# A change to a kernel

A Trainium2 kernel in Tile for eight cores. Each change is traced through the code before it is run; then its result is given, and at the end why.

## The inputs

From the reference program:

~~~python
kernel_name = 'mk_flamingo_gated_d1_seqx_r8_923132'
~~~

The reference program's inputs, by name, type and shape, before any split over the cores:

~~~text
x: bfloat16 [32, 64, 512]
ctx_4096: bfloat16 [32, 64, 512]
mask_1x1xSxS2_ff0: bfloat16 [1, 1, 64, 64]
g_xattn: bfloat16 [1]
g_ffn: bfloat16 [1]
L0_xattn_Wq: bfloat16 [4096, 512]
L0_xattn_Wk: bfloat16 [1024, 512]
L0_xattn_Wv: bfloat16 [1024, 512]
L0_xattn_Wo: bfloat16 [512, 4096]
L0_xattn_q_norm_w: bfloat16 [128]
L0_xattn_k_norm_w: bfloat16 [128]
L0_ffn_gate_w: bfloat16 [16, 512]
L0_ffn_w_gate_up: bfloat16 [16, 256, 512]
L0_ffn_w_down: bfloat16 [16, 512, 128]
L0_ffn_shared_w_gate_up: bfloat16 [1024, 512]
L0_ffn_shared_w_down: bfloat16 [512, 512]
~~~

## The kernel

This version passes the check below.

~~~python
from concourse import mybir
from concourse.masks import make_identity
import concourse.bass as bass
BF = mybir.dt.bfloat16
F32 = mybir.dt.float32
FH = mybir.dt.float16
ALU = mybir.AluOpType
ACT = mybir.ActivationFunctionType
AX = mybir.AxisListType
PSUM = bass.MemoryType.PSUM
def input_shard_spec():
    C = ("core_a", "core_b", "hbm")
    return {
        "x": (C, None, None),
        "ctx_4096": (C, None, None),
        "L0_xattn_Wq": (C, None),
        "L0_xattn_Wo": (None, C),
        "L0_ffn_w_gate_up": (C, None, None),
        "L0_ffn_w_down": (C, None, None),
        "L0_ffn_shared_w_gate_up": (C, None),
        "L0_ffn_shared_w_down": (C, None),
    }
def kernel(tc, ins, outs):
    nc = tc.nc
    out = outs[0]
    x, ctx = ins["x"], ins["ctx_4096"]
    Wq, Wk, Wv, Wo = (ins["L0_xattn_" + n] for n in ("Wq", "Wk", "Wv", "Wo"))
    GU, DN = ins["L0_ffn_w_gate_up"], ins["L0_ffn_w_down"]
    SGU, SD, GW = ins["L0_ffn_shared_w_gate_up"], ins["L0_ffn_shared_w_down"], ins["L0_ffn_gate_w"]
    mask = ins["mask_1x1xSxS2_ff0"]
    groups = [list(range(8))]
    NG = 8
    with (
        tc.sbuf_pool(name="per", bufs=1) as per,
        tc.sbuf_pool(name="wk", bufs=2) as wk,
        tc.tile_pool(name="psA", bufs=2, space=PSUM) as psA,
        tc.tile_pool(name="psB", bufs=1, space=PSUM) as psB,
    ):
        early_cm = tc.sbuf_pool(name="early", bufs=1)
        early = early_cm.__enter__()
        ctx_n = early.tile([128, 2, 512], BF, name="ctx_n")
        x_n = per.tile([128, 2, 512], BF, name="x_n")
        wq_n = early.tile([128, 4, 512], BF, name="wq_n")
        wk_n = early.tile([128, 8, 512], BF, name="wk_n")
        wv_n = early.tile([128, 8, 512], BF, name="wv_n")
        wo_n = early.tile([128, 4, 512], BF, name="wo_n")
        gu_n = early.tile([128, 4, 512], BF, name="gu_n")
        dn_n = early.tile([128, 2, 4, 128], BF, name="dn_n")
        sgu_n = early.tile([128, 512], BF, name="sgu_n")
        sd_n = early.tile([64, 512], BF, name="sd_n")
        gw_n = early.tile([16, 512], BF, name="gw_n")
        maskt = per.tile([128, 64], BF, name="maskt")
        nw = per.tile([128, 2], BF, name="nw")
        gts = per.tile([128, 2], BF, name="gts")
        ctx_r = ctx[:, :, :].rearrange("(t b) s d -> (b s) t d", b=2)
        x_r = x[:, :, :].rearrange("(t b) s d -> (b s) t d", b=2)
        wk_r = Wk[:, :].rearrange("(a p) f -> p a f", p=128)
        wv_r = Wv[:, :].rearrange("(a p) f -> p a f", p=128)
        nc.sync.dma_start(out=ctx_n[:], in_=ctx_r)
        nc.scalar.dma_start(out=wk_n[:, 0:4, :], in_=wk_r[:, 0:4, :])
        nc.sync.dma_start(out=wq_n[:], in_=Wq[:, :].rearrange("(a p) f -> p a f", p=128))
        nc.scalar.dma_start(out=wk_n[:, 4:8, :], in_=wk_r[:, 4:8, :])
        nc.sync.dma_start(out=x_n[:], in_=x_r)
        nc.sync.dma_start(out=wv_n[:, 0:4, :], in_=wv_r[:, 0:4, :])
        nc.sync.dma_start(out=wv_n[:, 4:8, :], in_=wv_r[:, 4:8, :])
        mask2 = mask[:, :, :, :].rearrange("a b q k -> (a b q) k")
        nc.sync.dma_start(out=maskt[0:64, :], in_=mask2)
        nc.sync.dma_start(out=maskt[64:128, :], in_=mask2)
        nc.sync.dma_start(out=wo_n[:], in_=Wo[:, :].rearrange("(a p) f -> p a f", p=128))
        nc.sync.dma_start(out=gu_n[:], in_=GU[:, :, :].rearrange("e (a p) f -> p (e a) f", p=128))
        nc.sync.dma_start(out=dn_n[:], in_=DN[:, :, :].rearrange("e (a p) f -> p e a f", p=128))
        nc.sync.dma_start(out=sgu_n[:], in_=SGU[:, :])
        nc.sync.dma_start(out=sd_n[:], in_=SD[:, :])
        nc.sync.dma_start(out=gw_n[:], in_=GW[:, :])
        with nc.allow_non_contiguous_dma(reason="tiny"):
            nc.sync.dma_start(out=nw[:, 0:1], in_=ins["L0_xattn_q_norm_w"][:].unsqueeze(1))
            nc.sync.dma_start(out=nw[:, 1:2], in_=ins["L0_xattn_k_norm_w"][:].unsqueeze(1))
            nc.sync.dma_start(out=gts[:, 0:1], in_=ins["g_xattn"][:].unsqueeze(0).broadcast_to([128, 1]))
            nc.sync.dma_start(out=gts[:, 1:2], in_=ins["g_ffn"][:].unsqueeze(0).broadcast_to([128, 1]))
        ident = per.tile([128, 128], BF, name="ident")
        make_identity(nc, ident[:])
        identh = per.tile([128, 128], FH, name="identh")
        nc.vector.tensor_copy(out=identh[:], in_=ident[:])
        ones1 = per.tile([128, 1], BF, name="ones1")
        nc.vector.memset(ones1[:], 1.0)
        mhalf = per.tile([128, 8], F32, name="mhalf")
        nc.vector.memset(mhalf[:], -0.5)
        sel = per.tile([16, 16, 128], FH, name="sel")
        nc.vector.tensor_copy(out=sel[:], in_=ident[0:16, 0:16].unsqueeze(2).broadcast_to([16, 16, 128]))
        iota = per.tile([128, 16], F32, name="iota")
        nc.gpsimd.iota(iota[:], [[1, 16]], base=0, channel_multiplier=0, allow_small_or_imprecise_dtypes=True)
        ptz = []
        for i in range(2):
            z = per.tile([128, 2, 4, 128], FH, name=f"ptz{i}")
            nc.gpsimd.memset(z[:], 0.0)
            ptz.append(z)
        flip = [0]
        rot = [0]
        def big(shape, dt, name):
            rot[0] = (rot[0] + 1) % 5
            if rot[0] < 2:
                return psA.tile(shape, dt, name=name, tag="big")
            return psB.tile(shape, dt, name=name, tag=("op", "sp", "pt")[rot[0] - 2])
        def evac(out_ap, in_ap, eng=None):
            if eng is None:
                flip[0] ^= 1
                eng = "v" if flip[0] else "s"
            if eng == "v":
                nc.vector.tensor_copy(out=out_ap, in_=in_ap)
            else:
                nc.scalar.copy(out=out_ap, in_=in_ap)
        def trans(dst, src, nblk, n=128, p=128, tag="tr"):
            pass
        def transpose_rows(nat, T, na, rows=128, eng=None, dt=BF):
            idn = ident if dt == BF else identh
            step = max(1, min(na, 2))
            for a0 in range(0, na, step):
                ps = big([128, step, 4, rows], dt, "ps_tr")
                for a in range(step):
                    for kb in range(4):
                        nc.tensor.transpose(ps[:, a, kb, :], nat(a0 + a)[:, kb * 128:(kb + 1) * 128], idn[0:rows, 0:rows])
                evac(T[:, :, a0 * rows:(a0 + step) * rows].rearrange("p k (a f) -> p a k f", f=rows), ps[:], eng)
        wq_t = early.tile([128, 4, 512], BF, name="wq_t")
        wo_t = early.tile([128, 4, 512], BF, name="wo_t")
        gu_t = per.tile([128, 4, 512], BF, name="gu_t")
        m_t = per.tile([128, 1792], BF, name="m_t")
        wq_all = per.tile([128, 8, 4, 512], BF, name="wq_all")
        wo_all = per.tile([128, 8, 4, 512], BF, name="wo_all")
        wkT = early.tile([128, 4, 1024], BF, name="wkT")
        wvT = early.tile([128, 4, 1024], BF, name="wvT")
        ctxT = early.tile([128, 4, 256], BF, name="ctxT")
        xT = per.tile([128, 4, 256], FH, name="xT")
        gT = per.tile([128, 4, 16], BF, name="gT")
        transpose_rows(lambda a: ctx_n[:, a, :], ctxT, 2)
        transpose_rows(lambda a: wk_n[:, a, :], wkT[:, :, 0:512], 4)
        transpose_rows(lambda a: wq_n[:, a, :], wq_t, 4)
        def gather(cc, dst, src, sem):
            return cc.remote_dma_broadcast_einops(dst, src, remote_sem=sem, repeat="R p f -> S p R f")
        def prep_wo():
            for h0 in range(0, 4, 2):
                ps = big([128, 2, 4, 128], BF, "ps_wo")
                for h in range(2):
                    for a in range(4):
                        nc.tensor.transpose(ps[:, h, a, :], wo_n[:, a, (h0 + h) * 128:(h0 + h + 1) * 128], ident[:])
                evac(wo_t[:, h0:h0 + 2, :], ps[:].rearrange("p h a f -> p h (a f)"))
        with tc.collective(replica_groups=groups, shared_outs=[wq_all[:], wo_all[:]], sems=2) as cc:
            inc0 = gather(cc, wq_all[:].rearrange("p r k f -> p r (k f)"), wq_t[:].rearrange("p k f -> p (k f)"), cc.sems[0])
            prep_wo()
            inc1 = gather(cc, wo_all[:].rearrange("p r k f -> p r (k f)"), wo_t[:].rearrange("p k f -> p (k f)"), cc.sems[1])
            cc.wait_inc(cc.sems[0], inc0, acquire=[wq_all[:]])
            cc.wait_inc(cc.sems[1], inc1, acquire=[wo_all[:]])
        def prep_ffn():
            transpose_rows(lambda a: gu_n[:, a, :], gu_t, 4)
            transpose_rows(lambda a: sgu_n[:], m_t[:, 0:512].rearrange("p (k f) -> p k f", k=4), 1)
            ps = big([128, 4, 64], BF, "ps_sd")
            for kb in range(4):
                nc.tensor.transpose(ps[:, kb, :], sd_n[:, kb * 128:(kb + 1) * 128], ident[0:64, 0:64])
            evac(m_t[:, 512:768].rearrange("p (k f) -> p k f", k=4), ps[:])
            ps = big([128, 8, 128], BF, "ps_dn")
            for e in range(2):
                for a in range(4):
                    nc.tensor.transpose(ps[:, e * 4 + a, :], dn_n[:, e, a, :], ident[:])
            evac(m_t[:, 768:1792].rearrange("p (a f) -> p a f", a=8), ps[:])
        ps = big([128, 4, 16], BF, "ps_g")
        for kb in range(4):
            nc.tensor.transpose(ps[:, kb, :], gw_n[:, kb * 128:(kb + 1) * 128], ident[0:16, 0:16])
        evac(gT[:], ps[:])
        def layernorm(src, dst, lo=None):
            st = wk.tile([128, 6], F32, name="st")
            mv = wk.tile([128, 2], F32, name="mv")
            rs = wk.tile([128, 1], F32, name="rs")
            nc.vector.bn_stats(out=st[:], in_=src)
            nc.vector.bn_aggr(out=mv[:], in_=st[:])
            nc.vector.tensor_scalar(out=rs[:], in0=mv[:, 1:2], scalar1=1e-5, scalar2=None, op0=ALU.add)
            nc.gpsimd.tensor_tensor(out=rs[:], in0=rs[:], in1=mhalf[:, 0:1], op=ALU.pow)
            nc.vector.tensor_scalar(out=dst, in0=src, scalar1=mv[:, 0:1], scalar2=rs[:], op0=ALU.subtract, op1=ALU.mult)
            if lo is not None:
                f = wk.tile([128, 512], F32, name="lnf")
                nc.vector.tensor_scalar(out=f[:], in0=src, scalar1=mv[:, 0:1], scalar2=rs[:], op0=ALU.subtract, op1=ALU.mult)
                nc.gpsimd.tensor_tensor(out=lo, in0=f[:], in1=dst, op=ALU.subtract)
        xh = per.tile([128, 2, 512], FH, name="xh")
        for t in range(2):
            layernorm(x_n[:, t, :], xh[:, t, :])
        transpose_rows(lambda a: xh[:, a, :], xT, 2, dt=FH)
        wqk = per.tile([128, 1], F32, name="wqk")
        nc.vector.tensor_tensor(out=wqk[:], in0=nw[:, 0:1], in1=nw[:, 1:2], op=ALU.mult)
        kT = per.tile([128, 8, 256], FH, name="kT")
        v_sb = per.tile([128, 2, 1024], FH, name="v_sb")
        kh = early.tile([128, 2, 1024], FH, name="kh")
        ksq = early.tile([128, 2, 1024], F32, name="ksq")
        kss = early.tile([128, 2, 8], F32, name="kss")
        krs = early.tile([128, 2, 8], F32, name="krs")
        for half in range(2):
            if half == 1:
                transpose_rows(lambda a: wk_n[:, 4 + a, :], wkT[:, :, 512:1024], 4)
            for t in range(2):
                hs = slice(half * 512, half * 512 + 512)
                kp = big([128, 512], F32, "kp")
                for kb in range(4):
                    nc.tensor.matmul(kp[:], ctxT[:, kb, t * 128:(t + 1) * 128], wkT[:, kb, hs], start=kb == 0, stop=kb == 3)
                nc.scalar.activation(out=ksq[:, t, hs], in_=kp[:], func=ACT.Square)
                gs = slice(half * 4, half * 4 + 4)
                nc.vector.tensor_reduce(out=kss[:, t, gs], in_=ksq[:, t, hs].rearrange("p (g f) -> p g f", f=128), axis=AX.X, op=ALU.add)
                nc.vector.tensor_scalar(out=krs[:, t, gs], in0=kss[:, t, gs], scalar1=1.0 / 128, scalar2=1e-5, op0=ALU.mult, op1=ALU.add)
                nc.gpsimd.tensor_tensor(out=krs[:, t, gs], in0=krs[:, t, gs], in1=mhalf[:, 0:4], op=ALU.pow)
                nc.vector.tensor_tensor(
                    out=kh[:, t, hs].rearrange("p (g f) -> p g f", f=128),
                    in0=kp[:].rearrange("p (g f) -> p g f", f=128),
                    in1=krs[:, t, gs].unsqueeze(2).broadcast_to([128, 4, 128]), op=ALU.mult)
                ps = big([128, 4, 128], FH, "ps_k")
                for g in range(4):
                    nc.tensor.transpose(ps[:, g, :], kh[:, t, (half * 4 + g) * 128:(half * 4 + g + 1) * 128], identh[:])
                nc.vector.tensor_scalar(out=kT[:, gs, t * 128:(t + 1) * 128], in0=ps[:], scalar1=wqk[:], scalar2=None, op0=ALU.mult)
        transpose_rows(lambda a: wv_n[:, a, :], wvT, 8)
        for half in range(2):
            for t in range(2):
                hs = slice(half * 512, half * 512 + 512)
                vp = big([128, 512], F32, "vp")
                for kb in range(4):
                    nc.tensor.matmul(vp[:], ctxT[:, kb, t * 128:(t + 1) * 128], wvT[:, kb, hs], start=kb == 0, stop=kb == 3)
                evac(v_sb[:, t, hs], vp[:])
        prep_ffn()
        early_cm.__exit__(None, None, None)
        late_cm = tc.tile_pool(name="late", bufs=1, reuse_waits="tile")
        late = late_cm.__enter__()
        gu_all = late.tile([128, 8, 4, 512], BF, name="gu_all")
        m_all = late.tile([128, 8, 1792], BF, name="m_all")
        with tc.collective(replica_groups=groups, shared_outs=[gu_all[:], m_all[:]], sems=2, stream="ffn") as cc:
            inc2 = gather(cc, gu_all[:].rearrange("p r k f -> p r (k f)"), gu_t[:].rearrange("p k f -> p (k f)"), cc.sems[0])
            inc3 = gather(cc, m_all[:], m_t[:], cc.sems[1])
            cc.wait_inc(cc.sems[0], inc2, acquire=[gu_all[:]])
            cc.wait_inc(cc.sems[1], inc3, acquire=[m_all[:]])
        oT = per.tile([128, 32, 256], FH, name="oT")
        at = [psB.tile([128, 512], F32, name=f"at{t}", tag=f"acc{t}") for t in range(2)]
        for g in range(NG):
            q_sb = wk.tile([128, 4, 4, 64], FH, name="q_sb")
            q2 = wk.tile([128, 4, 4, 64], BF, name="q2")
            for hp in range(2):
                qp = psA.tile([128, 2, 256], F32, name="qp", tag="big")
                for j in range(2):
                    h = hp * 2 + j
                    for kb in range(4):
                        nc.tensor.matmul(qp[:, j, :], wq_all[:, g, kb, h * 128:(h + 1) * 128], xT[:, kb, :], start=kb == 0, stop=kb == 3)
                qv = qp[:].rearrange("p j (b s) -> p j b s", s=64)
                (nc.scalar.copy if hp else nc.vector.tensor_copy)(out=q_sb[:, :, hp * 2:hp * 2 + 2, :].rearrange("p b j s -> p j b s"), in_=qv)
                nc.scalar.activation(out=q2[:, :, hp * 2:hp * 2 + 2, :].rearrange("p b j s -> p j b s"), in_=qv, func=ACT.Square)
            ssq = psB.tile([128, 8], F32, name="ssq", tag="ssq")
            sp = psB.tile([128, 8, 64], F32, name="sp", tag="sp")
            for hp in range(2):
                for b in range(4):
                    i = hp * 4 + b
                    nc.tensor.matmul(ssq[:, i:i + 1], q2[:, b, hp * 2:hp * 2 + 2, :].rearrange("p j s -> p (j s)"), ones1[:], start=True, stop=True)
            for hp in range(2):
                for b in range(4):
                    i = hp * 4 + b
                    nc.tensor.matmul(sp[:, i, :], q_sb[:, b, hp * 2:hp * 2 + 2, :].rearrange("p j s -> p (j s)"), kT[:, g, b * 64:(b + 1) * 64], start=True, stop=True)
            rq = wk.tile([128, 8], F32, name="rq")
            nc.vector.tensor_scalar(out=rq[:], in0=ssq[:], scalar1=128e-5, scalar2=None, op0=ALU.add)
            nc.gpsimd.tensor_tensor(out=rq[:], in0=rq[:], in1=mhalf[:], op=ALU.pow)
            t1 = wk.tile([128, 8, 64], F32, name="t1")
            nc.vector.tensor_tensor(out=t1[:], in0=sp[:], in1=rq[:].unsqueeze(2).broadcast_to([128, 8, 64]), op=ALU.mult)
            nc.gpsimd.tensor_tensor(out=t1[:], in0=t1[:], in1=maskt[:].unsqueeze(1).broadcast_to([128, 8, 64]), op=ALU.add)
            nm = wk.tile([128, 8], F32, name="nm")
            nc.vector.tensor_reduce(out=nm[:], in_=t1[:], axis=AX.X, op=ALU.max)
            ex = wk.tile([128, 8, 64], FH, name="ex")
            nc.gpsimd.tensor_tensor(out=t1[:], in0=t1[:], in1=nm[:].unsqueeze(2).broadcast_to([128, 8, 64]), op=ALU.subtract)
            nc.scalar.activation(out=ex[:], in_=t1[:], func=ACT.Exp)
            sm = wk.tile([128, 8], F32, name="sm")
            nc.vector.tensor_reduce(out=sm[:], in_=ex[:], axis=AX.X, op=ALU.add)
            nc.vector.reciprocal(out=sm[:], in_=sm[:])
            pr = wk.tile([128, 2, 4, 64], FH, name="pr")
            nc.vector.tensor_tensor(out=pr[:].rearrange("p h b k -> p (h b) k"), in0=ex[:], in1=sm[:].unsqueeze(2).broadcast_to([128, 8, 64]), op=ALU.mult)
            pt = psB.tile([128, 2, 2, 128], FH, name="pt", tag="pt")
            for t in range(2):
                for hp in range(2):
                    nc.tensor.transpose(pt[:, t, hp, :], pr[:, hp, 2 * t:2 * t + 2, :].rearrange("p b k -> p (b k)"), identh[:])
            z = ptz[g % 2]
            for half in range(2):
                pp = slice(half * 64, half * 64 + 64)
                (nc.vector.tensor_copy if half else nc.scalar.copy)(
                    out=z[pp, :, :, pp],
                    in_=pt[pp].rearrange("p t hp (j s) -> p t (hp j) s", s=64))
            for t in range(2):
                op_ = psB.tile([128, 4, 128], F32, name="op_", tag="op")
                nc.tensor.matmul(op_[:].rearrange("p h s -> p (h s)"), v_sb[:, t, g * 128:(g + 1) * 128], z[:, t, :, :].rearrange("p h s -> p (h s)"), start=True, stop=True)
                nc.scalar.copy(out=oT[:, g * 4:g * 4 + 4, t * 128:(t + 1) * 128], in_=op_[:])
            for t in range(2):
                for h in range(4):
                    hd = g * 4 + h
                    nc.tensor.matmul(at[t][:], oT[:, hd, t * 128:(t + 1) * 128], wo_all[:, g, h, :], start=hd == 0, stop=hd == 31)
        tg = per.tile([128, 2], F32, name="tg")
        nc.scalar.activation(out=tg[:], in_=gts[:], func=ACT.Tanh)
        x1 = late.tile([128, 2, 512], F32, name="x1")
        x2h = late.tile([128, 2, 512], FH, name="x2h")
        x2T = late.tile([128, 4, 256], FH, name="x2T")
        x2l = late.tile([128, 2, 512], FH, name="x2l")
        x2lT = late.tile([128, 4, 256], FH, name="x2lT")
        cT = late.tile([16, 256], FH, name="cT")
        for t in range(2):
            nc.vector.scalar_tensor_tensor(out=x1[:, t, :], in0=at[t][:], scalar=tg[:, 0:1], in1=x_n[:, t, :], op0=ALU.mult, op1=ALU.add)
            layernorm(x1[:, t, :], x2h[:, t, :], x2l[:, t, :])
            ps = big([128, 4, 128], FH, "ps_x2")
            for kb in range(4):
                nc.tensor.transpose(ps[:, kb, :], x2h[:, t, kb * 128:(kb + 1) * 128], identh[:])
            evac(x2T[:, :, t * 128:(t + 1) * 128], ps[:])
        for t in range(2):
            ps = big([128, 4, 128], FH, "ps_x2")
            for kb in range(4):
                nc.tensor.transpose(ps[:, kb, :], x2l[:, t, kb * 128:(kb + 1) * 128], identh[:])
            evac(x2lT[:, :, t * 128:(t + 1) * 128], ps[:])
            lp = psB.tile([128, 16], F32, name="lp", tag="ssq")
            for part in range(2):
                for kb in range(4):
                    nc.tensor.matmul(lp[:], (x2T, x2lT)[part][:, kb, t * 128:(t + 1) * 128], gT[:, kb, :], start=part + kb == 0, stop=part + kb == 4)
            lg = wk.tile([128, 16], F32, name="lg")
            nc.vector.tensor_copy(out=lg[:], in_=lp[:])
            mx = wk.tile([128, 8], F32, name="mx")
            ix = wk.tile([128, 8], mybir.dt.uint32, name="ix")
            ixf = wk.tile([128, 2], F32, name="ixf")
            nc.vector.max(out=mx[:], in_=lg[:])
            nc.vector.max_index(out=ix[:], in_max=mx[:], in_values=lg[:])
            nc.vector.tensor_copy(out=ixf[:], in_=ix[:, 0:2])
            dd = wk.tile([128, 1], F32, name="dd")
            nc.vector.tensor_tensor(out=dd[:], in0=mx[:, 0:1], in1=mx[:, 1:2], op=ALU.subtract)
            nc.scalar.activation(out=dd[:], in_=dd[:], func=ACT.Tanh, scale=0.5)
            w12 = wk.tile([128, 2], F32, name="w12")
            nc.vector.tensor_scalar(out=w12[:, 0:1], in0=dd[:], scalar1=0.5, scalar2=0.5, op0=ALU.mult, op1=ALU.add)
            nc.vector.tensor_scalar(out=w12[:, 1:2], in0=dd[:], scalar1=-0.5, scalar2=0.5, op0=ALU.mult, op1=ALU.add)
            c1 = wk.tile([128, 16], F32, name="c1")
            c2 = wk.tile([128, 16], F32, name="c2")
            cb = wk.tile([128, 16], FH, name="cb")
            nc.vector.tensor_scalar(out=c1[:], in0=iota[:], scalar1=ixf[:, 0:1], scalar2=w12[:, 0:1], op0=ALU.is_equal, op1=ALU.mult)
            nc.vector.tensor_scalar(out=c2[:], in0=iota[:], scalar1=ixf[:, 1:2], scalar2=w12[:, 1:2], op0=ALU.is_equal, op1=ALU.mult)
            nc.vector.tensor_tensor(out=cb[:], in0=c1[:], in1=c2[:], op=ALU.add)
            cp = psB.tile([16, 128], FH, name="cp", tag="ssq")
            nc.tensor.transpose(cp[:], cb[:], identh[:])
            nc.vector.tensor_copy(out=cT[:, t * 128:(t + 1) * 128], in_=cp[:])
        yp = [psB.tile([128, 512], F32, name=f"yp{t}", tag=f"acc{t}") for t in range(2)]
        wq_flat = wq_all[:].rearrange("p r k f -> p (r k f)")
        acts = wq_flat[:, 8192:8192 + 5120].rearrange("p (i t) -> p i t", t=256)
        for i in range(20):
            gp = big([128, 2, 256], F32, "gp")
            for j in range(2):
                for kb in range(4):
                    if i < 4:
                        w = m_all[:, j * 4 + i, kb * 128:(kb + 1) * 128]
                    else:
                        r, el = (i - 4) // 2, (i - 4) % 2
                        o = el * 256 + j * 128
                        w = gu_all[:, r, kb, o:o + 128]
                    nc.tensor.matmul(gp[:, j, :], w, x2T[:, kb, :], start=kb == 0, stop=kb == 3)
            sg = wk.tile([128, 256], BF, name="sg")
            nc.scalar.activation(out=sg[:], in_=gp[:, 0, :], func=ACT.Silu)
            if i < 4:
                nc.vector.tensor_tensor(out=acts[:, i, :], in0=gp[:, 1, :], in1=sg[:], op=ALU.mult)
            else:
                e = i - 4
                if e % 2 == 0:
                    cbp = big([128, 2, 256], F32, "cbp")
                    for ee in range(2):
                        nc.tensor.matmul(cbp[:, ee, :], sel[:, e + ee, :], cT[:], start=True, stop=True)
                tm = wk.tile([128, 256], BF, name="tm")
                nc.vector.tensor_tensor(out=tm[:], in0=gp[:, 1, :], in1=sg[:], op=ALU.mult)
                nc.vector.tensor_tensor(out=acts[:, i, :], in0=cbp[:, e % 2, :], in1=tm[:], op=ALU.mult)
        y_bf = wq_flat[:, 13312:14336].rearrange("p (t f) -> p t f", t=2)
        y_all = [wq_flat[:, t * 4096:(t + 1) * 4096].rearrange("p (r f) -> p r f", r=8) for t in range(2)]
        out_r = out[:, :, :].rearrange("(r t b) s d -> t (b s) r d", t=2, b=2)
        with tc.collective(replica_groups=groups, shared_outs=[y_all[0], y_all[1]], sems=2, stream="out") as cc:
            for t in range(2):
                for i in range(20):
                    if i < 4:
                        w = m_all[:, :, 512 + i * 64:512 + (i + 1) * 64]
                        o = yp[t][:].rearrange("p (r f) -> p r f", r=8)
                    else:
                        r, el = (i - 4) // 2, (i - 4) % 2
                        w = m_all[:, r, 768 + el * 512:768 + (el + 1) * 512]
                        o = yp[t][:]
                    nc.tensor.matmul(o, acts[:, i, t * 128:(t + 1) * 128], w, start=i == 0, stop=i == 19)
                nc.vector.scalar_tensor_tensor(out=y_bf[:, t, :], in0=yp[t][:], scalar=tg[:, 1:2], in1=x1[:, t, :], op0=ALU.mult, op1=ALU.add)
                inc = cc.remote_dma_broadcast_einops(y_all[t], y_bf[:, t, :], remote_sem=cc.sems[t], repeat="R p f -> S p R f")
                cc.wait_inc(cc.sems[t], inc, acquire=[y_all[t]])
                nc.sync.dma_start(out=out_r[t], in_=y_all[t])
        late_cm.__exit__(None, None, None)
~~~

## The check

Each version is built for the chip and then run in the instruction-level simulator with its race detector on. The run must end, and the outputs must be finite and agree with the reference within bounds. A version can fail by a data race, a semaphore race, a deadlock, NaN or inf, wrong values, a read of memory that it has not written, or a refusal by the build. The simulator fills memory that was never written with NaN and refuses most reads of bytes that still belong to an earlier tile. Tile gives a tile its slot at its first write; tiles of one tag take their slots in the order in which the code first writes them, while other ready work may be reordered; a deadlock over slots is found when the kernel is built.

## Change 1, to the kernel above

~~~diff
--- before.py
+++ after.py
@@ -14,6 +14,7 @@
         "x": (C, None, None),
         "ctx_4096": (C, None, None),
         "L0_xattn_Wq": (C, None),
+        "L0_xattn_Wv": (C, None),
         "L0_xattn_Wo": (None, C),
         "L0_ffn_w_gate_up": (C, None, None),
         "L0_ffn_w_down": (C, None, None),
@@ -42,7 +43,7 @@
         x_n = per.tile([128, 2, 512], BF, name="x_n")
         wq_n = early.tile([128, 4, 512], BF, name="wq_n")
         wk_n = early.tile([128, 8, 512], BF, name="wk_n")
-        wv_n = early.tile([128, 8, 512], BF, name="wv_n")
+        wv_n = early.tile([128, 512], BF, name="wv_n")
         wo_n = early.tile([128, 4, 512], BF, name="wo_n")
         gu_n = early.tile([128, 4, 512], BF, name="gu_n")
         dn_n = early.tile([128, 2, 4, 128], BF, name="dn_n")
@@ -55,28 +56,12 @@
         ctx_r = ctx[:, :, :].rearrange("(t b) s d -> (b s) t d", b=2)
         x_r = x[:, :, :].rearrange("(t b) s d -> (b s) t d", b=2)
         wk_r = Wk[:, :].rearrange("(a p) f -> p a f", p=128)
-        wv_r = Wv[:, :].rearrange("(a p) f -> p a f", p=128)
-        nc.sync.dma_start(out=ctx_n[:], in_=ctx_r)
-        nc.scalar.dma_start(out=wk_n[:, 0:4, :], in_=wk_r[:, 0:4, :])
         nc.sync.dma_start(out=wq_n[:], in_=Wq[:, :].rearrange("(a p) f -> p a f", p=128))
-        nc.scalar.dma_start(out=wk_n[:, 4:8, :], in_=wk_r[:, 4:8, :])
-        nc.sync.dma_start(out=x_n[:], in_=x_r)
-        nc.sync.dma_start(out=wv_n[:, 0:4, :], in_=wv_r[:, 0:4, :])
-        nc.sync.dma_start(out=wv_n[:, 4:8, :], in_=wv_r[:, 4:8, :])
-        mask2 = mask[:, :, :, :].rearrange("a b q k -> (a b q) k")
-        nc.sync.dma_start(out=maskt[0:64, :], in_=mask2)
-        nc.sync.dma_start(out=maskt[64:128, :], in_=mask2)
-        nc.sync.dma_start(out=wo_n[:], in_=Wo[:, :].rearrange("(a p) f -> p a f", p=128))
-        nc.sync.dma_start(out=gu_n[:], in_=GU[:, :, :].rearrange("e (a p) f -> p (e a) f", p=128))
-        nc.sync.dma_start(out=dn_n[:], in_=DN[:, :, :].rearrange("e (a p) f -> p e a f", p=128))
-        nc.sync.dma_start(out=sgu_n[:], in_=SGU[:, :])
-        nc.sync.dma_start(out=sd_n[:], in_=SD[:, :])
-        nc.sync.dma_start(out=gw_n[:], in_=GW[:, :])
-        with nc.allow_non_contiguous_dma(reason="tiny"):
-            nc.sync.dma_start(out=nw[:, 0:1], in_=ins["L0_xattn_q_norm_w"][:].unsqueeze(1))
-            nc.sync.dma_start(out=nw[:, 1:2], in_=ins["L0_xattn_k_norm_w"][:].unsqueeze(1))
-            nc.sync.dma_start(out=gts[:, 0:1], in_=ins["g_xattn"][:].unsqueeze(0).broadcast_to([128, 1]))
-            nc.sync.dma_start(out=gts[:, 1:2], in_=ins["g_ffn"][:].unsqueeze(0).broadcast_to([128, 1]))
+        nc.scalar.dma_start(out=ctx_n[:], in_=ctx_r)
+        nc.sync.dma_start(out=wk_n[:, 0:4, :], in_=wk_r[:, 0:4, :])
+        nc.scalar.dma_start(out=x_n[:], in_=x_r)
+        nc.sync.dma_start(out=wk_n[:, 4:8, :], in_=wk_r[:, 4:8, :])
+        nc.sync.dma_start(out=wv_n[:], in_=Wv[:, :])
         ident = per.tile([128, 128], BF, name="ident")
         make_identity(nc, ident[:])
         identh = per.tile([128, 128], FH, name="identh")
@@ -96,11 +81,15 @@
             ptz.append(z)
         flip = [0]
         rot = [0]
+        inatt = []
         def big(shape, dt, name):
+            if inatt:
+                return psB.tile(shape, dt, name=name, tag="op", bufs=2)
             rot[0] = (rot[0] + 1) % 5
             if rot[0] < 2:
                 return psA.tile(shape, dt, name=name, tag="big")
-            return psB.tile(shape, dt, name=name, tag=("op", "sp", "pt")[rot[0] - 2])
+            tag = ("op", "sp", "pt")[rot[0] - 2]
+            return psB.tile(shape, dt, name=name, tag=tag, bufs=2 if tag == "op" else 1)
         def evac(out_ap, in_ap, eng=None):
             if eng is None:
                 flip[0] ^= 1
@@ -120,35 +109,76 @@
                     for kb in range(4):
                         nc.tensor.transpose(ps[:, a, kb, :], nat(a0 + a)[:, kb * 128:(kb + 1) * 128], idn[0:rows, 0:rows])
                 evac(T[:, :, a0 * rows:(a0 + step) * rows].rearrange("p k (a f) -> p a k f", f=rows), ps[:], eng)
-        wq_t = early.tile([128, 4, 512], BF, name="wq_t")
-        wo_t = early.tile([128, 4, 512], BF, name="wo_t")
+        wq_t = [early.tile([128, 4, 256], BF, name=f"wq_t{h}") for h in range(2)]
+        wo_t = [early.tile([128, 2, 512], BF, name=f"wo_t{h}") for h in range(2)]
+        wv_t = early.tile([128, 4, 128], BF, name="wv_t")
         gu_t = per.tile([128, 4, 512], BF, name="gu_t")
         m_t = per.tile([128, 1792], BF, name="m_t")
-        wq_all = per.tile([128, 8, 4, 512], BF, name="wq_all")
-        wo_all = per.tile([128, 8, 4, 512], BF, name="wo_all")
+        wq_all = [per.tile([128, 8, 4, 256], BF, name=f"wq_all{h}") for h in range(2)]
+        wo_all = [per.tile([128, 8, 2, 512], BF, name=f"wo_all{h}") for h in range(2)]
         wkT = early.tile([128, 4, 1024], BF, name="wkT")
-        wvT = early.tile([128, 4, 1024], BF, name="wvT")
+        wvT = early.tile([128, 8, 4, 128], BF, name="wvT")
         ctxT = early.tile([128, 4, 256], BF, name="ctxT")
         xT = per.tile([128, 4, 256], FH, name="xT")
         gT = per.tile([128, 4, 16], BF, name="gT")
+        def gather(cc, dst, src, sem):
+            return cc.remote_dma_broadcast_einops(dst, src, remote_sem=sem, repeat="R p f -> S p R f")
+        def prep_wq(h):
+            ps = big([128, 2, 4, 128], BF, "ps_wq")
+            for a in range(2):
+                for kb in range(4):
+                    nc.tensor.transpose(ps[:, a, kb, :], wq_n[:, 2 * h + a, kb * 128:(kb + 1) * 128], ident[:])
+            nc.vector.tensor_copy(out=wq_t[h][:, :, 0:128], in_=ps[:, 0])
+            return nc.scalar.copy(out=wq_t[h][:, :, 128:256], in_=ps[:, 1])
+        def prep_wo(h):
+            ps = big([128, 2, 4, 128], BF, "ps_wo")
+            for j in range(2):
+                for a in range(4):
+                    nc.tensor.transpose(ps[:, j, a, :], wo_n[:, a, (2 * h + j) * 128:(2 * h + j + 1) * 128], ident[:])
+            nc.vector.tensor_copy(out=wo_t[h][:, 0, :], in_=ps[:, 0].rearrange("p a f -> p (a f)"))
+            return nc.scalar.copy(out=wo_t[h][:, 1, :], in_=ps[:, 1].rearrange("p a f -> p (a f)"))
+        def after(load, dep):
+            tc.add_manual_dep(load.ins, dep.ins.name, mybir.DependencyInfo(mybir.DependencyClass.Sync, mybir.DependencyReason.DATA), reason="dma queue order")
+        cc_cm = tc.collective(replica_groups=groups, shared_outs=[wq_all[0][:], wq_all[1][:], wo_all[0][:], wo_all[1][:], wvT[:]], sems=5)
+        cc = cc_cm.__enter__()
+        incs = []
+        def send(i, dst, src):
+            inc = gather(cc, dst, src, cc.sems[i])
+            cc.wait_inc(cc.sems[i], inc, acquire=[dst])
+        prep_wq(0)
+        send(0, wq_all[0][:].rearrange("p r k f -> p r (k f)"), wq_t[0][:].rearrange("p k f -> p (k f)"))
+        gate0 = prep_wq(1)
+        d = nc.sync.dma_start(out=wo_n[:], in_=Wo[:, :].rearrange("(a p) f -> p a f", p=128))
+        after(d, gate0)
+        mask2 = mask[:, :, :, :].rearrange("a b q k -> (a b q) k")
+        for h in range(2):
+            d = nc.sync.dma_start(out=maskt[h * 64:h * 64 + 64, :], in_=mask2)
+            after(d, gate0)
+        with nc.allow_non_contiguous_dma(reason="tiny"):
+            for d in (
+                nc.sync.dma_start(out=nw[:, 0:1], in_=ins["L0_xattn_q_norm_w"][:].unsqueeze(1)),
+                nc.sync.dma_start(out=nw[:, 1:2], in_=ins["L0_xattn_k_norm_w"][:].unsqueeze(1)),
+                nc.sync.dma_start(out=gts[:, 0:1], in_=ins["g_xattn"][:].unsqueeze(0).broadcast_to([128, 1])),
+                nc.sync.dma_start(out=gts[:, 1:2], in_=ins["g_ffn"][:].unsqueeze(0).broadcast_to([128, 1])),
+            ):
+                after(d, gate0)
         transpose_rows(lambda a: ctx_n[:, a, :], ctxT, 2)
         transpose_rows(lambda a: wk_n[:, a, :], wkT[:, :, 0:512], 4)
-        transpose_rows(lambda a: wq_n[:, a, :], wq_t, 4)
-        def gather(cc, dst, src, sem):
-            return cc.remote_dma_broadcast_einops(dst, src, remote_sem=sem, repeat="R p f -> S p R f")
-        def prep_wo():
-            for h0 in range(0, 4, 2):
-                ps = big([128, 2, 4, 128], BF, "ps_wo")
-                for h in range(2):
-                    for a in range(4):
-                        nc.tensor.transpose(ps[:, h, a, :], wo_n[:, a, (h0 + h) * 128:(h0 + h + 1) * 128], ident[:])
-                evac(wo_t[:, h0:h0 + 2, :], ps[:].rearrange("p h a f -> p h (a f)"))
-        with tc.collective(replica_groups=groups, shared_outs=[wq_all[:], wo_all[:]], sems=2) as cc:
-            inc0 = gather(cc, wq_all[:].rearrange("p r k f -> p r (k f)"), wq_t[:].rearrange("p k f -> p (k f)"), cc.sems[0])
-            prep_wo()
-            inc1 = gather(cc, wo_all[:].rearrange("p r k f -> p r (k f)"), wo_t[:].rearrange("p k f -> p (k f)"), cc.sems[1])
-            cc.wait_inc(cc.sems[0], inc0, acquire=[wq_all[:]])
-            cc.wait_inc(cc.sems[1], inc1, acquire=[wo_all[:]])
+        ps = big([128, 4, 128], BF, "ps_wv")
+        for kb in range(4):
+            nc.tensor.transpose(ps[:, kb, :], wv_n[:, kb * 128:(kb + 1) * 128], ident[:])
+        gate1 = nc.scalar.copy(out=wv_t[:], in_=ps[:])
+        send(1, wvT[:].rearrange("p r k f -> p r (k f)"), wv_t[:].rearrange("p k f -> p (k f)"))
+        send(2, wq_all[1][:].rearrange("p r k f -> p r (k f)"), wq_t[1][:].rearrange("p k f -> p (k f)"))
+        def late_loads(gate):
+            for d in (
+                nc.sync.dma_start(out=gu_n[:], in_=GU[:, :, :].rearrange("e (a p) f -> p (e a) f", p=128)),
+                nc.sync.dma_start(out=dn_n[:], in_=DN[:, :, :].rearrange("e (a p) f -> p e a f", p=128)),
+                nc.sync.dma_start(out=sgu_n[:], in_=SGU[:, :]),
+                nc.sync.dma_start(out=sd_n[:], in_=SD[:, :]),
+                nc.sync.dma_start(out=gw_n[:], in_=GW[:, :]),
+            ):
+                after(d, gate)
         def prep_ffn():
             transpose_rows(lambda a: gu_n[:, a, :], gu_t, 4)
             transpose_rows(lambda a: sgu_n[:], m_t[:, 0:512].rearrange("p (k f) -> p k f", k=4), 1)
@@ -161,10 +191,10 @@
                 for a in range(4):
                     nc.tensor.transpose(ps[:, e * 4 + a, :], dn_n[:, e, a, :], ident[:])
             evac(m_t[:, 768:1792].rearrange("p (a f) -> p a f", a=8), ps[:])
-        ps = big([128, 4, 16], BF, "ps_g")
-        for kb in range(4):
-            nc.tensor.transpose(ps[:, kb, :], gw_n[:, kb * 128:(kb + 1) * 128], ident[0:16, 0:16])
-        evac(gT[:], ps[:])
+            ps = big([128, 4, 16], BF, "ps_g")
+            for kb in range(4):
+                nc.tensor.transpose(ps[:, kb, :], gw_n[:, kb * 128:(kb + 1) * 128], ident[0:16, 0:16])
+            evac(gT[:], ps[:])
         def layernorm(src, dst, lo=None):
             st = wk.tile([128, 6], F32, name="st")
             mv = wk.tile([128, 2], F32, name="mv")
@@ -210,84 +240,163 @@
                 ps = big([128, 4, 128], FH, "ps_k")
                 for g in range(4):
                     nc.tensor.transpose(ps[:, g, :], kh[:, t, (half * 4 + g) * 128:(half * 4 + g + 1) * 128], identh[:])
-                nc.vector.tensor_scalar(out=kT[:, gs, t * 128:(t + 1) * 128], in0=ps[:], scalar1=wqk[:], scalar2=None, op0=ALU.mult)
-        transpose_rows(lambda a: wv_n[:, a, :], wvT, 8)
-        for half in range(2):
+                last_k = nc.vector.tensor_scalar(out=kT[:, gs, t * 128:(t + 1) * 128], in0=ps[:], scalar1=wqk[:], scalar2=None, op0=ALU.mult)
+                if half == 0 and t == 0:
+                    late_loads(last_k)
+        def v_proj(half):
             for t in range(2):
                 hs = slice(half * 512, half * 512 + 512)
-                vp = big([128, 512], F32, "vp")
-                for kb in range(4):
-                    nc.tensor.matmul(vp[:], ctxT[:, kb, t * 128:(t + 1) * 128], wvT[:, kb, hs], start=kb == 0, stop=kb == 3)
-                evac(v_sb[:, t, hs], vp[:])
-        prep_ffn()
-        early_cm.__exit__(None, None, None)
-        late_cm = tc.tile_pool(name="late", bufs=1, reuse_waits="tile")
-        late = late_cm.__enter__()
-        gu_all = late.tile([128, 8, 4, 512], BF, name="gu_all")
-        m_all = late.tile([128, 8, 1792], BF, name="m_all")
-        with tc.collective(replica_groups=groups, shared_outs=[gu_all[:], m_all[:]], sems=2, stream="ffn") as cc:
-            inc2 = gather(cc, gu_all[:].rearrange("p r k f -> p r (k f)"), gu_t[:].rearrange("p k f -> p (k f)"), cc.sems[0])
-            inc3 = gather(cc, m_all[:], m_t[:], cc.sems[1])
-            cc.wait_inc(cc.sems[0], inc2, acquire=[gu_all[:]])
-            cc.wait_inc(cc.sems[1], inc3, acquire=[m_all[:]])
+                vp = psB.tile([128, 512], F32, name="vp", tag="op", bufs=2)
+                for kb in range(4):
+                    nc.tensor.matmul(vp[:].rearrange("p (r f) -> p r f", r=4), ctxT[:, kb, t * 128:(t + 1) * 128], wvT[:, half * 4:half * 4 + 4, kb, :], start=kb == 0, stop=kb == 3)
+                evac(v_sb[:, t, hs], vp[:], "vs"[t])
         oT = per.tile([128, 32, 256], FH, name="oT")
-        at = [psB.tile([128, 512], F32, name=f"at{t}", tag=f"acc{t}") for t in range(2)]
-        for g in range(NG):
-            q_sb = wk.tile([128, 4, 4, 64], FH, name="q_sb")
-            q2 = wk.tile([128, 4, 4, 64], BF, name="q2")
-            for hp in range(2):
-                qp = psA.tile([128, 2, 256], F32, name="qp", tag="big")
-                for j in range(2):
-                    h = hp * 2 + j
-                    for kb in range(4):
-                        nc.tensor.matmul(qp[:, j, :], wq_all[:, g, kb, h * 128:(h + 1) * 128], xT[:, kb, :], start=kb == 0, stop=kb == 3)
-                qv = qp[:].rearrange("p j (b s) -> p j b s", s=64)
-                (nc.scalar.copy if hp else nc.vector.tensor_copy)(out=q_sb[:, :, hp * 2:hp * 2 + 2, :].rearrange("p b j s -> p j b s"), in_=qv)
-                nc.scalar.activation(out=q2[:, :, hp * 2:hp * 2 + 2, :].rearrange("p b j s -> p j b s"), in_=qv, func=ACT.Square)
-            ssq = psB.tile([128, 8], F32, name="ssq", tag="ssq")
-            sp = psB.tile([128, 8, 64], F32, name="sp", tag="sp")
+        acc = [psB.tile([128, 512], F32, name=f"at{t}", tag=f"acc{t}") for t in range(2)]
+        st_ = [dict() for _ in range(NG)]
+        def hi(i):
+            return i // 4, 2 * (i % 4)
+        def q_mm(i, hp):
+            half, s0 = hi(i)
+            qp = psA.tile([128, 2, 256], F32, name="qp", tag="big")
+            for j in range(2):
+                for kb in range(4):
+                    nc.tensor.matmul(qp[:, j, :], wq_all[half][:, s0 + hp, kb, j * 128:(j + 1) * 128], xT[:, kb, :], start=kb == 0, stop=kb == 3)
+            st_[i]["qp", hp] = qp
+        def q_ev(i, hp):
+            d = st_[i]
+            if hp == 0:
+                d["q"] = wk.tile([128, 4, 4, 64], FH, name="q_sb")
+                d["q2"] = wk.tile([128, 4, 4, 64], BF, name="q2")
+            qv = d["qp", hp][:].rearrange("p j (b s) -> p j b s", s=64)
+            nc.vector.tensor_copy(out=d["q"][:, :, hp * 2:hp * 2 + 2, :].rearrange("p b j s -> p j b s"), in_=qv)
+            nc.scalar.activation(out=d["q2"][:, :, hp * 2:hp * 2 + 2, :].rearrange("p b j s -> p j b s"), in_=qv, func=ACT.Square)
+        def s_mm(i):
+            d = st_[i]
+            _, s0 = hi(i)
+            d["ssq"] = ssq = psB.tile([128, 8], F32, name="ssq", tag="pt")
+            d["sp"] = sp = psB.tile([128, 8, 64], F32, name="sp", tag="sp")
             for hp in range(2):
                 for b in range(4):
-                    i = hp * 4 + b
-                    nc.tensor.matmul(ssq[:, i:i + 1], q2[:, b, hp * 2:hp * 2 + 2, :].rearrange("p j s -> p (j s)"), ones1[:], start=True, stop=True)
+                    n = hp * 4 + b
+                    nc.tensor.matmul(ssq[:, n:n + 1], d["q2"][:, b, hp * 2:hp * 2 + 2, :].rearrange("p j s -> p (j s)"), ones1[:], start=True, stop=True)
             for hp in range(2):
                 for b in range(4):
-                    i = hp * 4 + b
-                    nc.tensor.matmul(sp[:, i, :], q_sb[:, b, hp * 2:hp * 2 + 2, :].rearrange("p j s -> p (j s)"), kT[:, g, b * 64:(b + 1) * 64], start=True, stop=True)
-            rq = wk.tile([128, 8], F32, name="rq")
-            nc.vector.tensor_scalar(out=rq[:], in0=ssq[:], scalar1=128e-5, scalar2=None, op0=ALU.add)
+                    n = hp * 4 + b
+                    nc.tensor.matmul(sp[:, n, :], d["q"][:, b, hp * 2:hp * 2 + 2, :].rearrange("p j s -> p (j s)"), kT[:, s0 + hp, b * 64:(b + 1) * 64], start=True, stop=True)
+        def c_rq(i):
+            d = st_[i]
+            d["rq"] = rq = wk.tile([128, 8], F32, name="rq")
+            nc.vector.tensor_scalar(out=rq[:], in0=d["ssq"][:], scalar1=128e-5, scalar2=None, op0=ALU.add)
             nc.gpsimd.tensor_tensor(out=rq[:], in0=rq[:], in1=mhalf[:], op=ALU.pow)
-            t1 = wk.tile([128, 8, 64], F32, name="t1")
-            nc.vector.tensor_tensor(out=t1[:], in0=sp[:], in1=rq[:].unsqueeze(2).broadcast_to([128, 8, 64]), op=ALU.mult)
+        def c_t1(i):
+            d = st_[i]
+            d["t1"] = t1 = wk.tile([128, 8, 64], F32, name="t1")
+            nc.vector.tensor_tensor(out=t1[:], in0=d["sp"][:], in1=d["rq"][:].unsqueeze(2).broadcast_to([128, 8, 64]), op=ALU.mult)
             nc.gpsimd.tensor_tensor(out=t1[:], in0=t1[:], in1=maskt[:].unsqueeze(1).broadcast_to([128, 8, 64]), op=ALU.add)
+        def c_max(i):
+            d = st_[i]
+            t1 = d["t1"]
             nm = wk.tile([128, 8], F32, name="nm")
             nc.vector.tensor_reduce(out=nm[:], in_=t1[:], axis=AX.X, op=ALU.max)
-            ex = wk.tile([128, 8, 64], FH, name="ex")
             nc.gpsimd.tensor_tensor(out=t1[:], in0=t1[:], in1=nm[:].unsqueeze(2).broadcast_to([128, 8, 64]), op=ALU.subtract)
-            nc.scalar.activation(out=ex[:], in_=t1[:], func=ACT.Exp)
+        def c_exp(i):
+            d = st_[i]
+            d["ex"] = ex = wk.tile([128, 8, 64], FH, name="ex")
+            nc.scalar.activation(out=ex[:], in_=d["t1"][:], func=ACT.Exp)
+        def c_pr(i):
+            d = st_[i]
+            ex = d["ex"]
             sm = wk.tile([128, 8], F32, name="sm")
             nc.vector.tensor_reduce(out=sm[:], in_=ex[:], axis=AX.X, op=ALU.add)
             nc.vector.reciprocal(out=sm[:], in_=sm[:])
-            pr = wk.tile([128, 2, 4, 64], FH, name="pr")
+            d["pr"] = pr = wk.tile([128, 2, 4, 64], FH, name="pr")
             nc.vector.tensor_tensor(out=pr[:].rearrange("p h b k -> p (h b) k"), in0=ex[:], in1=sm[:].unsqueeze(2).broadcast_to([128, 8, 64]), op=ALU.mult)
+        def pt_mm(i):
+            d = st_[i]
             pt = psB.tile([128, 2, 2, 128], FH, name="pt", tag="pt")
             for t in range(2):
                 for hp in range(2):
-                    nc.tensor.transpose(pt[:, t, hp, :], pr[:, hp, 2 * t:2 * t + 2, :].rearrange("p b k -> p (b k)"), identh[:])
-            z = ptz[g % 2]
+                    nc.tensor.transpose(pt[:, t, hp, :], d["pr"][:, hp, 2 * t:2 * t + 2, :].rearrange("p b k -> p (b k)"), identh[:])
+            z = ptz[i % 2]
             for half in range(2):
                 pp = slice(half * 64, half * 64 + 64)
                 (nc.vector.tensor_copy if half else nc.scalar.copy)(
                     out=z[pp, :, :, pp],
                     in_=pt[pp].rearrange("p t hp (j s) -> p t (hp j) s", s=64))
-            for t in range(2):
-                op_ = psB.tile([128, 4, 128], F32, name="op_", tag="op")
-                nc.tensor.matmul(op_[:].rearrange("p h s -> p (h s)"), v_sb[:, t, g * 128:(g + 1) * 128], z[:, t, :, :].rearrange("p h s -> p (h s)"), start=True, stop=True)
-                nc.scalar.copy(out=oT[:, g * 4:g * 4 + 4, t * 128:(t + 1) * 128], in_=op_[:])
-            for t in range(2):
-                for h in range(4):
-                    hd = g * 4 + h
-                    nc.tensor.matmul(at[t][:], oT[:, hd, t * 128:(t + 1) * 128], wo_all[:, g, h, :], start=hd == 0, stop=hd == 31)
+        def pv_mm(i):
+            _, s0 = hi(i)
+            z = ptz[i % 2]
+            for t in range(2):
+                op_ = psB.tile([128, 4, 128], F32, name="op_", tag="op", bufs=2)
+                for hp in range(2):
+                    nc.tensor.matmul(op_[:, 2 * hp:2 * hp + 2, :], v_sb[:, t, (s0 + hp) * 128:(s0 + hp + 1) * 128], z[:, t, 2 * hp:2 * hp + 2, :], start=True, stop=True)
+                st_[i]["op", t] = op_
+        def o_ev(i):
+            for t in range(2):
+                nc.scalar.copy(out=oT[:, i * 4:i * 4 + 4, t * 128:(t + 1) * 128], in_=st_[i]["op", t][:])
+        def o_mm(t, i):
+            half, s0 = hi(i)
+            for j in range(4):
+                hd = i * 4 + j
+                nc.tensor.matmul(acc[t][:], oT[:, hd, t * 128:(t + 1) * 128], wo_all[half][:, s0 + j // 2, j % 2, :], start=hd == 0, stop=hd == 31)
+        late_ = {}
+        def open_ffn():
+            cc_cm.__exit__(None, None, None)
+            early_cm.__exit__(None, None, None)
+            late_["cm"] = tc.tile_pool(name="late", bufs=1, reuse_waits="tile")
+            late_["p"] = late_["cm"].__enter__()
+            late_["gu"] = gu_all = late_["p"].tile([128, 8, 4, 512], BF, name="gu_all")
+            late_["m"] = m_all = late_["p"].tile([128, 8, 1792], BF, name="m_all")
+            with tc.collective(replica_groups=groups, shared_outs=[gu_all[:], m_all[:]], sems=2, stream="ffn") as c2:
+                inc2 = gather(c2, gu_all[:].rearrange("p r k f -> p r (k f)"), gu_t[:].rearrange("p k f -> p (k f)"), c2.sems[0])
+                inc3 = gather(c2, m_all[:], m_t[:], c2.sems[1])
+                c2.wait_inc(c2.sems[0], inc2, acquire=[gu_all[:]])
+                c2.wait_inc(c2.sems[1], inc3, acquire=[m_all[:]])
+        ET = mybir.EngineType
+        fill = {5: [(0, 0), (0, 1)], 6: [(0, 2), (0, 3)], 7: [(0, 4), (0, 5)], 8: [(1, 1), (1, 2), (1, 3), (0, 6)], 9: [(1, 5), (0, 7), (1, 6), (1, 7)]}
+        pre = {8: [(1, 0)], 9: [(1, 4)]}
+        with tc.manual_schedule(engines={ET.PE, ET.Activation, ET.DVE, ET.Pool}):
+            inatt.append(1)
+            for i in range(NG + 2):
+                if 1 <= i <= NG:
+                    c_t1(i - 1)
+                if i < NG:
+                    q_mm(i, 0)
+                    q_ev(i, 0)
+                if i >= 2:
+                    pt_mm(i - 2)
+                if 1 <= i <= NG:
+                    c_max(i - 1)
+                if i < NG:
+                    q_mm(i, 1)
+                    q_ev(i, 1)
+                for c in pre.get(i, ()):
+                    o_mm(*c)
+                if i >= 2:
+                    pv_mm(i - 2)
+                    o_ev(i - 2)
+                if i < NG:
+                    s_mm(i)
+                    c_rq(i)
+                if 1 <= i <= NG:
+                    c_exp(i - 1)
+                    c_pr(i - 1)
+                if i < 2:
+                    v_proj(i)
+                if i == 0:
+                    prep_wo(0)
+                    send(3, wo_all[0][:].rearrange("p r h f -> p r (h f)"), wo_t[0][:].rearrange("p h f -> p (h f)"))
+                    prep_wo(1)
+                    send(4, wo_all[1][:].rearrange("p r h f -> p r (h f)"), wo_t[1][:].rearrange("p h f -> p (h f)"))
+                if i == 2:
+                    prep_ffn()
+                if i == 3:
+                    open_ffn()
+                for c in fill.get(i, ()):
+                    o_mm(*c)
+        late, late_cm, gu_all, m_all = late_["p"], late_["cm"], late_["gu"], late_["m"]
+        at = acc
+        inatt.clear()
         tg = per.tile([128, 2], F32, name="tg")
         nc.scalar.activation(out=tg[:], in_=gts[:], func=ACT.Tanh)
         x1 = late.tile([128, 2, 512], F32, name="x1")
@@ -308,7 +417,7 @@
             for kb in range(4):
                 nc.tensor.transpose(ps[:, kb, :], x2l[:, t, kb * 128:(kb + 1) * 128], identh[:])
             evac(x2lT[:, :, t * 128:(t + 1) * 128], ps[:])
-            lp = psB.tile([128, 16], F32, name="lp", tag="ssq")
+            lp = psB.tile([128, 16], F32, name="lp", tag="pt")
             for part in range(2):
                 for kb in range(4):
                     nc.tensor.matmul(lp[:], (x2T, x2lT)[part][:, kb, t * 128:(t + 1) * 128], gT[:, kb, :], start=part + kb == 0, stop=part + kb == 4)
@@ -332,12 +441,12 @@
             nc.vector.tensor_scalar(out=c1[:], in0=iota[:], scalar1=ixf[:, 0:1], scalar2=w12[:, 0:1], op0=ALU.is_equal, op1=ALU.mult)
             nc.vector.tensor_scalar(out=c2[:], in0=iota[:], scalar1=ixf[:, 1:2], scalar2=w12[:, 1:2], op0=ALU.is_equal, op1=ALU.mult)
             nc.vector.tensor_tensor(out=cb[:], in0=c1[:], in1=c2[:], op=ALU.add)
-            cp = psB.tile([16, 128], FH, name="cp", tag="ssq")
+            cp = psB.tile([16, 128], FH, name="cp", tag="pt")
             nc.tensor.transpose(cp[:], cb[:], identh[:])
             nc.vector.tensor_copy(out=cT[:, t * 128:(t + 1) * 128], in_=cp[:])
         yp = [psB.tile([128, 512], F32, name=f"yp{t}", tag=f"acc{t}") for t in range(2)]
-        wq_flat = wq_all[:].rearrange("p r k f -> p (r k f)")
-        acts = wq_flat[:, 8192:8192 + 5120].rearrange("p (i t) -> p i t", t=256)
+        wq_flat = [w[:].rearrange("p r k f -> p (r k f)") for w in wq_all]
+        acts = wq_flat[1][:, 0:5120].rearrange("p (i t) -> p i t", t=256)
         for i in range(20):
             gp = big([128, 2, 256], F32, "gp")
             for j in range(2):
@@ -362,8 +471,8 @@
                 tm = wk.tile([128, 256], BF, name="tm")
                 nc.vector.tensor_tensor(out=tm[:], in0=gp[:, 1, :], in1=sg[:], op=ALU.mult)
                 nc.vector.tensor_tensor(out=acts[:, i, :], in0=cbp[:, e % 2, :], in1=tm[:], op=ALU.mult)
-        y_bf = wq_flat[:, 13312:14336].rearrange("p (t f) -> p t f", t=2)
-        y_all = [wq_flat[:, t * 4096:(t + 1) * 4096].rearrange("p (r f) -> p r f", r=8) for t in range(2)]
+        y_bf = wq_flat[1][:, 5120:6144].rearrange("p (t f) -> p t f", t=2)
+        y_all = [wq_flat[0][:, t * 4096:(t + 1) * 4096].rearrange("p (r f) -> p r f", r=8) for t in range(2)]
         out_r = out[:, :, :].rearrange("(r t b) s d -> t (b s) r d", t=2, b=2)
         with tc.collective(replica_groups=groups, shared_outs=[y_all[0], y_all[1]], sems=2, stream="out") as cc:
             for t in range(2):
~~~

### Trace

1. The diff, hunk by hunk.
   - Shard spec: `L0_xattn_Wv` gets `(C, None)`.
   - `wv_n` becomes `[128, 512]`.
   - Loads: reordered over sync and scalar; mask, norm, gate, Wo and FFN loads move later.
   - `big`: `inatt` branch to tag `op`, which gets `bufs=2`.
   - `wq_t`, `wo_t`, `wq_all`, `wo_all` split into halves; `wv_t` new; `wvT` is `[128, 8, 4, 128]`.
   - One collective with five semaphores, opened by hand; `after` adds manual dependencies.
   - `gT` preparation moves into `prep_ffn`.
   - Attention becomes a skewed loop under `manual_schedule`, each trip covering two kv groups; `open_ffn` closes the collective and `early` at trip 3.
   - `lp`, `cp` and the new `ssq` use tag `pt`; `acts`, `y_bf`, `y_all` move into the two `wq_all` tiles.

2. PSUM banks. `psA` holds `big` × 2. `psB` holds `op` × 2, `sp`, `pt`, `acc0`, `acc1`, which is 6; tag `ssq` is gone. The total is 8, the number of banks the Trainium skill gives per partition. Largest tiles: `ps_wq` is 2·4·128·2 = 2048 bytes and `vp` is 512·4 = 2048. Each fits one bank.

3. SBUF. `wv_n` falls from 8192 to 1024 bytes per partition and `wv_t` adds 1024. `wvT` stays 8192. Each `wq_all` half is 8·4·256·2 = 16384, two making the old 32768; `wo_all` likewise. `early` shrinks, so no space question arises.

4. The Wv shard. Wv has 1024 rows, as the old `wv_n` of 8 blocks of 128 shows, so a core gets 128 rows. `wv_t[:, kb, f]` is the transpose of its block; the gather puts rank r at `wvT[:, r]`. `v_proj(half)` reads `wvT[:, half * 4:half * 4 + 4, kb, :]`, 4·128 = 512 moving columns, and writes `v_sb` columns `half*512` on. Group r therefore lands at `r*128`, where `pv_mm` looks for it.

5. Head order. `prep_wq(h)` transposes `wq_n[:, 2 * h + a, ...]`, so half h holds local heads 2h and 2h+1 of every rank. Trip 0: half 0, s0 0, groups 0 and 1. Trip 3: s0 6, groups 6 and 7. Trip 4: half 1, s0 0. Trip 7: half 1, groups 6 and 7. `q_mm` reads rank `s0 + hp`, `s_mm` uses `kT[:, s0 + hp, ...]`, and `pv_mm` uses V group `s0 + hp` for columns `2*hp : 2*hp+2`. `o_mm` multiplies j by `wo_all[half][:, s0 + j // 2, j % 2, :]`; j = 2·hp + local head, which agrees. All 32 heads occur once.

6. Could `acc` start or stop out of turn? For t = 0 the order is 0,1 (trip 5), 2,3, 4,5, 6, 7. For t = 1: `pre[8]` gives 0, then 1,2,3; `pre[9]` gives 4, then 5,6,7. `start` is first and `stop` last in each, and the two accumulators have separate banks. `oT` for (0,5) is written by `o_ev(5)` in trip 7 before the fill; (0,6) by `o_ev(6)` in trip 8; both i = 7 uses follow `o_ev(7)` in trip 9.

7. `pv_mm` now puts two `start=True` matmuls in one bank. By the Trainium skill `first_mm` clears written bits and not data; the first product is one complete matmul over columns 0–255, the second over 256–511. Nothing accumulates afterwards, so the values stand.

8. Can the fixed order on PE, Activation, DVE and Pool deadlock over slots? In this kernel a cycle needs a first write placed at or before the last use of the slot's earlier tile.
   - `pt`, one slot: trip 2 runs `pt_mm(0)`, whose two copies follow at once, then `s_mm(2)` with `ssq`, read by `c_rq(2)`; trip 3 starts `pt_mm(1)` after that.
   - `sp`: `sp(i)` is last read by `c_t1(i)` at the head of trip i+1, before `s_mm(i+1)`.
   - `op`: `pv_mm` takes two and `o_ev` frees both; `vp`, `ps_wo` and the `prep_ffn` tiles are each evacuated before two more arrive.
   - `big` in `psA`: each `qp` is evacuated straight after its matmuls.
   - `wk`, two slots: `rq`, `t1`, `ex` and `pr` live at most into the next trip; `pr(i-2)` is transposed before `pr(i-1)` is written.
   Program order itself satisfies every slot wait.

9. Manual dependencies: does a gate wait for a load that waits for it? `gate0` needs only `wq_n`, loaded first, and `ident`. The loads behind it are `wo_n`, `maskt`, `nw` and `gts`. `last_k` needs `wqk`, hence `nw`, hence `gate0`; behind it come the FFN loads and `gw_n`, whose readers are all in `prep_ffn` at trip 2. No loop forms. The DMAs carry a Sync edge, not queue order.

10. Sends. Each has its own semaphore, 0 to 4, with one `inc` and one wait, so no wait can be met by another's increments. Every core issues send i before waiting on i, and send i's source depends on no later semaphore. In trip 0 `v_proj(0)` needs send 1, issued above. The `wo` sends need only `wo_n`. Waiting in the fixed order therefore delays but does not close a cross-core cycle.

11. `open_ffn` at trip 3 reuses `early` space. Last users in the loop: `wo_n` and `wo_t` in trip 0, `wvT` and `ctxT` in trip 1, `gu_n`, `dn_n`, `sgu_n`, `sd_n`, `gw_n` in trip 2. All precede the exit in code, and `reuse_waits="tile"` gives the late tiles waits on them. Peers' writes to `gu_all` run inside a collective listing it in `shared_outs`. The first collective, which owns `wvT`, exits before `early`.

12. First reads. `v_sb` for trip 2's `pv_mm(0)` (groups 0, 1) and for trip 4's (groups 4, 5) is written in trips 0 and 1. `gT` is written at trip 2 and first read by `lp`. The zero blocks of `ptz` stay untouched, since the copies hit only `z[pp, :, :, pp]`. Pool operands are all SBUF, and only DVE and Activation read PSUM.

13. Tail views. Each `wq_flat` has 8192 elements. `acts` takes 0–5119 and `y_bf` 5120–6143 of the second; `y_all` takes 0–4095 and 4096–8191 of the first. They are disjoint, and the last reads of both halves precede the tail. `lp` and `cp` on `pt` alternate with rotated `big` tiles that are evacuated first; `cbp` lives across one further `gp`, which takes another slot.

14. Weighing. No step produced a fault. The riskiest new access is the remote write of `gu_all` and `m_all` over `early` space in mid-attention; it is closed by the order in step 11, `reuse_waits="tile"` and `shared_outs`. The remaining doubt is the hand-opened collective that crosses into `manual_schedule`, whose internals the printed lines do not show. The forecast is that the version passes.

Verdict before the run: it passes the check (chance of passing: 77 in 100).

### Result

The version passed the check.

## Why change 1 passed

A near version deadlocked:

~~~text
concourse.bass_interp.DeadlockException: Deadlock detected!
Tile ps_wo_424 (needed by I-425, InstMatmult from kernel.py::134) is waiting for a slot of tag 'sp' of pool 'psB' (bufs=1); all of that tag's slots are held by sp_392.
If the tiles on a line above must be live at the same time, raise bufs= for their tag or give some of them another tag.
Core 0, ins I-426, InstMatmult from kernel.py::134 deadlocked waiting for instruction I-425, InstMatmult from kernel.py::134 to start in instruction I-426
Core 0, ins I-427, InstMatmult from kernel.py::134 deadlocked waiting for instruction I-426, InstMatmult from kernel.py::134 to start in instruction I-427
[cut]
~~~

From that version to this one:

~~~diff
--- before.py
+++ after.py
@@ -82,5 +82,8 @@
         flip = [0]
         rot = [0]
+        inatt = []
         def big(shape, dt, name):
+            if inatt:
+                return psB.tile(shape, dt, name=name, tag="op", bufs=2)
             rot[0] = (rot[0] + 1) % 5
             if rot[0] < 2:
@@ -354,4 +357,5 @@
         pre = {8: [(1, 0)], 9: [(1, 4)]}
         with tc.manual_schedule(engines={ET.PE, ET.Activation, ET.DVE, ET.Pool}):
+            inatt.append(1)
             for i in range(NG + 2):
                 if 1 <= i <= NG:
@@ -393,4 +397,5 @@
         late, late_cm, gu_all, m_all = late_["p"], late_["cm"], late_["gu"], late_["m"]
         at = acc
+        inatt.clear()
         tg = per.tile([128, 2], F32, name="tg")
         nc.scalar.activation(out=tg[:], in_=gts[:], func=ACT.Tanh)
~~~

The place most easily broken is trip 0. `s_mm(0)` writes the `sp` tile, and its only reader, `c_t1(0)`, comes at the head of trip 1. Between them stand `prep_wo(0)` and `prep_wo(1)`, whose `big` tiles need slots.

The rotation makes 17 `big` calls before the loop. The 18th, the first `ps_wo`, therefore has `rot[0]` equal to 3, which is tag `sp` with one slot. The near version had only the rotation, and its message says exactly this: `ps_wo_424` waits for tag `sp` of `psB`, held by `sp_392`.

Under `manual_schedule` the DVE copy of `ps_wo` in `prep_wo` comes before `c_t1(0)`. The transposes wait for `c_t1(0)` to free `sp`, and `c_t1(0)` stands on DVE behind the copy that waits for the transposes. The message names the tile and its holder; the DVE link is read from the code.

`inatt.append(1)` and `return psB.tile(shape, dt, name=name, tag="op", bufs=2)` move these tiles to `op`, where every tile is evacuated before a third one is written into its two slots. The old kernel was safe because its `big` calls stood outside the attention loop. The deciding rule is that Tile frees a slot only after every access to its tile. The message shows the holder, and the check states that a slot is taken at the first write, in code order within a tag.

The trace in hindsight. The forecast was right. Step 8 decided it: it placed the last read of `sp(i)` at the head of trip i+1 and listed `ps_wo` and the `prep_ffn` tiles under `op`, evacuated before more arrive. It did not say that `inatt` is what keeps them off `sp`; that stands only in step 1. Step 14 ranked the reuse of `early` space as riskiest, while the near version broke on the slot of `sp`. Step 10 has one false sentence: the `wo` sends need more than `wo_n`. Their transposes stand on PE behind `s_mm(0)` and `v_proj(0)`, so they also wait for sends 0 and 1, and they need a PSUM slot. The step's conclusion holds, because those sends are earlier. The waiting it speaks of is done by the readers of the acquired buffers, since `cc.wait_inc` as called in this kernel executes nothing and holds no engine. The pass settles, for the simulator, step 14's doubt about the hand-opened collective inside `manual_schedule`, which rested on lines not printed. Nothing is shown for a chip: not run.

To carry over. When a helper that rotates over PSUM tags is called inside a skewed loop with fixed engine order, count its calls to find the tag each one takes, and check that no tile live across a trip holds that tag's only slot.
